# Attention softmax of the fused gate-and-attention phase: maximum subtraction folded into the exponential on ScalarE, and the order of VectorE's late steps

A Trainium2 kernel in raw Bass, reviewed for correctness before it was run.

## The reference

~~~python
import numpy as np
import jax
import jax.numpy as jnp
def _softmax(x, axis=-1):
    return jax.nn.softmax(x, axis=axis)
def _gelu(x):
    return jax.nn.gelu(x, approximate=True)
def _silu(x):
    return jax.nn.silu(x)
def _sigmoid(x):
    return jax.nn.sigmoid(x)
def _layernorm(x, axis=-1, eps=1e-05):
    m = jnp.mean(x, axis=axis, keepdims=True)
    v = jnp.var(x, axis=axis, keepdims=True)
    return (x - m) / jnp.sqrt(v + eps)
def _scatter_add(tgt, idx, src, axis=0):
    return tgt.at[idx].add(src)
def _segment_sum(src, seg, n):
    return jax.ops.segment_sum(src, seg, n)
kernel_name = 'mk_conv_preact_d4_conv_nchw512_r2_067964'
def setup_inputs(seed: int=0):
    np.random.seed(seed)
    _w = jnp.asarray
    def _rec_inputs():
        import jax
        import jax.numpy as jnp
        _gk = jax.random.key(seed)
        x = -0.0003957 + 1 * jax.random.normal(jax.random.fold_in(_gk, 1), (256, 256, 7, 7), jnp.float32)
        return x
    x = _rec_inputs()
    def _L0_conv_setup():
        import jax, jax.numpy as jnp
        from jax import lax
        import numpy as np
        NUM_CLASSES = 42871
        C = 256
        KH = KW = 1
        B = 256
        H = W = 7
        key = jax.random.key(seed)
        kx, kw = jax.random.split(key)
        x = jax.random.normal(kx, (B, C, H, W), dtype=jnp.float32)
        labels = jnp.arange(B, dtype=jnp.int64)
        weight = jax.random.normal(kw, (NUM_CLASSES, C, KH, KW), dtype=jnp.float32) * 0.02
        bias = jnp.zeros((NUM_CLASSES,), dtype=jnp.float32)
        return {'x': x, 'labels': labels, 'weight': weight, 'bias': bias}
    _L0_conv_all = _L0_conv_setup()
    _L0_conv_in = {k: v for k, v in _L0_conv_all.items() if k in ('labels', 'weight', 'bias')}
    del _L0_conv_all
    def _L1_conv_setup():
        import jax, jax.numpy as jnp
        import numpy as np
        DIM = 16
        EPS = 1e-15
        BN_EPS = 1e-05
        def _conv(x, w, groups=1):
            return jax.lax.conv_general_dilated(x, w, window_strides=(1, 1), padding='SAME', feature_group_count=groups, dimension_numbers=('NCHW', 'OIHW', 'NCHW'))
        key = jax.random.key(seed)
        ks = jax.random.split(key, 5)
        B, Cin, H, W = (8, 256, 32, 32)
        total_dim = 256
        C3 = 3 * total_dim
        x = jax.random.normal(ks[0], (B, Cin, H, W), dtype=jnp.float32)
        w_qkv = jax.random.normal(ks[1], (C3, Cin, 1, 1), dtype=jnp.float32) * 0.02
        w_dw = jax.random.normal(ks[2], (C3, 1, 5, 5), dtype=jnp.float32) * 0.02
        w_pw = jax.random.normal(ks[3], (C3, C3 // (3 * DIM), 1, 1), dtype=jnp.float32) * 0.02
        w_proj = jax.random.normal(ks[4], (256, 2 * total_dim, 1, 1), dtype=jnp.float32) * 0.02
        bn_gamma = jnp.ones((256,), jnp.float32)
        bn_beta = jnp.zeros((256,), jnp.float32)
        bn_mean = jnp.zeros((256,), jnp.float32)
        bn_var = jnp.ones((256,), jnp.float32)
        return {'x': x, 'w_qkv': w_qkv, 'w_dw': w_dw, 'w_pw': w_pw, 'w_proj': w_proj, 'bn_gamma': bn_gamma, 'bn_beta': bn_beta, 'bn_mean': bn_mean, 'bn_var': bn_var}
    _L1_conv_all = _L1_conv_setup()
    _L1_conv_in = {k: v for k, v in _L1_conv_all.items() if k in ('w_qkv', 'w_dw', 'w_pw', 'w_proj', 'bn_gamma', 'bn_beta', 'bn_mean', 'bn_var')}
    del _L1_conv_all
    def _L2_conv_setup():
        import jax, jax.numpy as jnp
        import numpy as np
        GROUPS = 32
        LOG_2PI = float(np.log(2.0 * np.pi))
        key = jax.random.key(seed)
        ks = jax.random.split(key, 5)
        b, c, h, w = (32, 256, 56, 56)
        g = GROUPS
        return {'x': jax.random.normal(ks[0], (b, c, h, w), dtype=jnp.float32), 'weight': jax.random.normal(ks[1], (1, g, 1, 1), dtype=jnp.float32), 'bias': jnp.ones((1, g, 1, 1), dtype=jnp.float32), 'one': jnp.ones((1, g, 1), dtype=jnp.float32), 'zero': jax.random.normal(ks[2], (1, g, 1), dtype=jnp.float32), 'theta': jax.random.uniform(ks[3], (1, 2, 1, 1), dtype=jnp.float32), 'scale': jnp.ones((1,), dtype=jnp.float32)}
    _L2_conv_all = _L2_conv_setup()
    _L2_conv_in = {k: v for k, v in _L2_conv_all.items() if k in ('weight', 'bias', 'one', 'zero', 'theta', 'scale')}
    del _L2_conv_all
    def _L3_conv_setup():
        import jax, jax.numpy as jnp
        import numpy as np
        B, C, H, W = (4, 256, 32, 32)
        CK = C // 8
        key = jax.random.key(seed)
        k1, k2, k3, k4, k5 = jax.random.split(key, 5)
        x = jax.random.normal(k1, (B, C, H, W), dtype=jnp.float32)
        Wq = jax.random.normal(k2, (CK, C), dtype=jnp.float32) * (1.0 / np.sqrt(C))
        Wk = jax.random.normal(k3, (CK, C), dtype=jnp.float32) * (1.0 / np.sqrt(C))
        Wv = jax.random.normal(k4, (C, C), dtype=jnp.float32) * (1.0 / np.sqrt(C))
        gamma = jax.random.normal(k5, (1,), dtype=jnp.float32)
        return {'x': x, 'Wq': Wq, 'Wk': Wk, 'Wv': Wv, 'gamma': gamma}
    _L3_conv_all = _L3_conv_setup()
    _L3_conv_in = {k: v for k, v in _L3_conv_all.items() if k in ('Wq', 'Wk', 'Wv', 'gamma')}
    del _L3_conv_all
    return {'x': x, 'L0_conv_labels': _L0_conv_in['labels'], 'L0_conv_weight': _L0_conv_in['weight'], 'L0_conv_bias': _L0_conv_in['bias'], 'L1_conv_w_qkv': _L1_conv_in['w_qkv'], 'L1_conv_w_dw': _L1_conv_in['w_dw'], 'L1_conv_w_pw': _L1_conv_in['w_pw'], 'L1_conv_w_proj': _L1_conv_in['w_proj'], 'L1_conv_bn_gamma': _L1_conv_in['bn_gamma'], 'L1_conv_bn_beta': _L1_conv_in['bn_beta'], 'L1_conv_bn_mean': _L1_conv_in['bn_mean'], 'L1_conv_bn_var': _L1_conv_in['bn_var'], 'L2_conv_weight': _L2_conv_in['weight'], 'L2_conv_bias': _L2_conv_in['bias'], 'L2_conv_one': _L2_conv_in['one'], 'L2_conv_zero': _L2_conv_in['zero'], 'L2_conv_theta': _L2_conv_in['theta'], 'L2_conv_scale': _L2_conv_in['scale'], 'L3_conv_Wq': _L3_conv_in['Wq'], 'L3_conv_Wk': _L3_conv_in['Wk'], 'L3_conv_Wv': _L3_conv_in['Wv'], 'L3_conv_gamma': _L3_conv_in['gamma']}
def reference(x, L0_conv_labels, L0_conv_weight, L0_conv_bias, L1_conv_w_qkv, L1_conv_w_dw, L1_conv_w_pw, L1_conv_w_proj, L1_conv_bn_gamma, L1_conv_bn_beta, L1_conv_bn_mean, L1_conv_bn_var, L2_conv_weight, L2_conv_bias, L2_conv_one, L2_conv_zero, L2_conv_theta, L2_conv_scale, L3_conv_Wq, L3_conv_Wk, L3_conv_Wv, L3_conv_gamma):
    import jax
    import jax.numpy as jnp
    def _L0_conv_ref(x, labels, weight, bias):
        import jax, jax.numpy as jnp
        from jax import lax
        import numpy as np
        NUM_CLASSES = 42871
        C = 256
        KH = KW = 1
        B = 256
        H = W = 7
        labels_unique = jnp.unique(labels, size=labels.shape[0], fill_value=0)
        w_sub = weight[labels_unique]
        b_sub = bias[labels_unique]
        logits = lax.conv_general_dilated(x, w_sub, window_strides=(1, 1), padding='VALID', dimension_numbers=('NCHW', 'OIHW', 'NCHW'))
        return logits + b_sub[None, :, None, None]
    def _L1_conv_ref(x, w_qkv, w_dw, w_pw, w_proj, bn_gamma, bn_beta, bn_mean, bn_var):
        import jax, jax.numpy as jnp
        import numpy as np
        DIM = 16
        EPS = 1e-15
        BN_EPS = 1e-05
        def _conv(x, w, groups=1):
            return jax.lax.conv_general_dilated(x, w, window_strides=(1, 1), padding='SAME', feature_group_count=groups, dimension_numbers=('NCHW', 'OIHW', 'NCHW'))
        qkv = _conv(x, w_qkv)
        C3 = qkv.shape[1]
        agg = _conv(_conv(qkv, w_dw, groups=C3), w_pw, groups=3 * DIM)
        qkv = jnp.concatenate([qkv, agg], axis=1)
        B, _, H, W = qkv.shape
        S = H * W
        qkv = qkv.reshape(B, -1, 3 * DIM, S)
        q, k, v = jnp.split(qkv, 3, axis=2)
        q = jax.nn.relu(q)
        k = jax.nn.relu(k)
        v = jnp.concatenate([v, jnp.ones_like(v[:, :, :1])], axis=2)
        vk = jnp.einsum('bhds,bhes->bhde', v, k)
        out = jnp.einsum('bhde,bhes->bhds', vk, q)
        out = out[:, :, :-1] / (out[:, :, -1:] + EPS)
        out = out.reshape(B, -1, H, W)
        y = _conv(out, w_proj)
        inv = bn_gamma / jnp.sqrt(bn_var + BN_EPS)
        y = y * inv[:, None, None] + (bn_beta - bn_mean * inv)[:, None, None]
        return y
    def _L2_conv_ref(x, weight, bias, one, zero, theta, scale):
        import jax, jax.numpy as jnp
        import numpy as np
        GROUPS = 32
        LOG_2PI = float(np.log(2.0 * np.pi))
        b, c, h, w = x.shape
        g = GROUPS
        cg = c // g
        hw = h * w
        bg = b * g
        v = x.reshape(bg, cg, hw)
        s = v.sum(axis=1)
        idx = jnp.argmax(s, axis=1)
        q_row = idx // w
        q_col = idx % w
        q_val = jnp.take_along_axis(v, idx[:, None, None], axis=2)[..., 0]
        sim_max = jnp.einsum('nc,ncs->ns', q_val, v)
        gap = v.mean(axis=2)
        sim_gap = jnp.einsum('nc,ncs->ns', gap, v)
        rows = jnp.arange(h, dtype=x.dtype)[:, None] * jnp.ones((1, w), dtype=x.dtype)
        cols = jnp.ones((h, 1), dtype=x.dtype) * jnp.arange(w, dtype=x.dtype)[None, :]
        pos = jnp.stack([rows, cols], axis=0)
        q_pos = jnp.stack([q_row, q_col], axis=1).astype(x.dtype)
        dist = jnp.abs(pos[None] - q_pos[:, :, None, None]) * theta
        sc = scale[0]
        gauss = jnp.exp(-0.5 * (dist / sc) ** 2 - jnp.log(sc) - 0.5 * LOG_2PI)
        D = gauss.mean(axis=1).reshape(b, g, hw)
        sim = sim_max.reshape(b, g, hw) * D * zero + sim_gap.reshape(b, g, hw) * one
        ctx = sim - sim.mean(axis=2, keepdims=True)
        std = jnp.std(sim, axis=2, keepdims=True, ddof=1) + 1e-05
        ctx = (ctx / std).reshape(b, g, h, w) * weight + bias
        gate = jax.nn.sigmoid(ctx)[:, :, None, :, :]
        gate = jnp.broadcast_to(gate, (b, g, cg, h, w)).reshape(b, c, h, w)
        return x * gate
    def _L3_conv_ref(x, Wq, Wk, Wv, gamma):
        import jax, jax.numpy as jnp
        import numpy as np
        B, C, H, W = (4, 256, 32, 32)
        CK = C // 8
        b, c, h, w = x.shape
        xf = x.reshape(b, c, h * w)
        f = jnp.einsum('oc,bcn->bon', Wq, xf)
        g = jnp.einsum('oc,bcn->bon', Wk, xf)
        hh = jnp.einsum('oc,bcn->bon', Wv, xf)
        scores = jnp.einsum('bki,bkj->bij', f, g)
        beta = jax.nn.softmax(scores, axis=1)
        o = jnp.einsum('bci,bij->bcj', hh, beta)
        out = gamma[0] * o + xf
        return out.reshape(b, c, h, w)
    def _gn(v, G=32, eps=1e-05):
        B_, C_, H_, W_ = v.shape
        g = v.reshape(B_, G, C_ // G, H_, W_)
        m = jnp.mean(g, axis=(2, 3, 4), keepdims=True)
        s = jnp.var(g, axis=(2, 3, 4), keepdims=True)
        return ((g - m) / jnp.sqrt(s + eps)).reshape(v.shape)
    def _ln_c(v, eps=1e-06):
        m = jnp.mean(v, axis=1, keepdims=True)
        s = jnp.var(v, axis=1, keepdims=True)
        return (v - m) / jnp.sqrt(s + eps)
    def _ln_t(v, eps=1e-05):
        m = jnp.mean(v, axis=-1, keepdims=True)
        s = jnp.var(v, axis=-1, keepdims=True)
        return (v - m) / jnp.sqrt(s + eps)
    def _to_tokens(v):
        B_, C_, H_, W_ = v.shape
        return v.reshape(B_, C_, H_ * W_).transpose(0, 2, 1)
    def _from_tokens(t, like):
        B_, C_, H_, W_ = like.shape
        return t.transpose(0, 2, 1).reshape(B_, C_, H_, W_)
    x = x + _L0_conv_ref(_gn(x), L0_conv_labels, L0_conv_weight, L0_conv_bias)
    x = x + _L1_conv_ref(_gn(x), L1_conv_w_qkv, L1_conv_w_dw, L1_conv_w_pw, L1_conv_w_proj, L1_conv_bn_gamma, L1_conv_bn_beta, L1_conv_bn_mean, L1_conv_bn_var)
    x = x + _L2_conv_ref(_gn(x), L2_conv_weight, L2_conv_bias, L2_conv_one, L2_conv_zero, L2_conv_theta, L2_conv_scale)
    x = x + _L3_conv_ref(_gn(x), L3_conv_Wq, L3_conv_Wk, L3_conv_Wv, L3_conv_gamma)
    return x
_drawn_inputs = setup_inputs
def setup_inputs(seed=0):
    import zlib
    import numpy as np
    out = dict(_drawn_inputs(seed))
    spreads = {'L0_conv_bias': (0.0, 0.1),
     'L1_conv_bn_gamma': (1.0, 0.6),
     'L1_conv_bn_beta': (0.0, 0.1),
     'L1_conv_bn_mean': (0.0, 0.1),
     'L1_conv_bn_var': (1.0, 0.6),
     'L2_conv_bias': (1.0, 0.6),
     'L2_conv_one': (1.0, 0.6)}
    factors = {'L1_conv_w_dw': 28.992, 'L1_conv_w_pw': 27.904, 'L2_conv_theta': 88.44}
    for name, (base, spread) in spreads.items():
        noise = np.random.default_rng([zlib.crc32(name.encode()), seed]).standard_normal(out[name].shape)
        drawn = base * np.exp(spread * noise) if base else spread * noise
        out[name] = jnp.asarray(drawn.astype(out[name].dtype))
    for name, factor in factors.items():
        out[name] = (out[name] * factor).astype(out[name].dtype)
    return out
~~~

## The kernel before

This version passed the check below.

Parts that the change does not touch are left out, as marked.

~~~python
C = 256
HW = 7
S = HW * HW
NB = 16
YB = HW * NB
COLS = S * NB
HALF = COLS // 2
KT = C // 128
GS = 8
D = 16
MT = 6
TAPS = 5
PR = 2 * S
HC = 4
VC = 2 * D + 1
VO = 128 + 8
QP = NB // 4
XC = HW * D
BIG = 1e30
def pair_of(ap, b):
    return ap.rearrange("p (r b) -> p b r", b=8)[:, b, :]
def settle(eng, met):
    eng.sem_inc(met, 1)
def setup_phase(nc, bass, mybir, ins, W, n_classes):
    from contextlib import ExitStack
    f32, i32 = mybir.dt.float32, mybir.dt.int32
    ALU = mybir.AluOpType
    AX = mybir.AxisListType
    ctx = ExitStack()
    with ctx:
        def sb(name, shape, dt=f32):
            return ctx.enter_context(nc.sbuf_tensor(name, shape, dt))
        def ps(name, shape):
            return ctx.enter_context(nc.psum_tensor(name, shape, f32))
        def sem(name):
            return ctx.enter_context(nc.semaphore(name))
# ... lines 37 to 105 left out
        def _(v):
# ... lines 107 to 145 left out
            link(v.tensor_tensor(bn_t[:, :], bn[:, 2, :], W["bn_scale"][:, :], ALU.mult))
            link(v.tensor_tensor(W["bn_shift"][:, :], bn[:, 1, :], bn_t[:, :], ALU.subtract))
            for g in range(0, conv_split, 8):
                conv_product(v, g)
# ... lines 150 to 172 left out
        def _(pool):
# ... lines 174 to 180 left out
            for u in range(KT):
                at = bass.IndirectOffsetOnAxis(ap=index[:, u:u + 1], axis=0)
                pool.indirect_dma_start(rows[:, u, :], None, ins["weight"], at).then_inc(gathered, 16)
                pool.indirect_dma_start(W["b_sub"][:, u:u + 1], None, ins["bias"], at).then_inc(gathered, 16)
            pool.wait_ge(tapped, HW * TAPS)
            for g in range(conv_split, 48, 8):
                conv_product(pool, g)
            pool.wait_ge(gathered, 64)
def layer_one_phase(nc, bass, mybir, ins, W, x2_out, fwd, back, chunks):
    from contextlib import ExitStack
    f32 = mybir.dt.float32
    ALU = mybir.AluOpType
    ACT = mybir.ActivationFunctionType
    AX = mybir.AxisListType
    ctx = ExitStack()
    with ctx:
        def sb(name, shape):
            return ctx.enter_context(nc.sbuf_tensor(name, shape, f32))
        def ps(name, shape):
            return ctx.enter_context(nc.psum_tensor(name, shape, f32))
        def sem(name):
            return ctx.enter_context(nc.semaphore(name))
# ... lines 203 to 209 left out
        cy = sb("cy", [XC, 2, 8, YB])
        kT = sb("kT", [PR, 2, 2, 128])
        vT = sb("vT", [PR, 2, 2, 2, HC, VC])
        vk = sb("vk", [128, 2, 2, 2, VO])
        rden = sb("rden", [128, 2, 8])
# ... lines 215 to 252 left out
        UN = 4 * QP
        ORDER = (1, 2, 0, 4, 5, 3)
        CONV_AT = {0: (0,), 1: (1,), 2: (2,), 3: (3,), 4: (4,), 5: (5,), 6: (6,), 8: (7,), 9: (8,), 10: (9,),
                   11: (10, 11)}
        PE_AHEAD = {3.25: [("stat", 0)], 5: [("stat", 1)], 7: [("layer0", 0)], 7.5: [("layer0", 1)],
                    8: [("layer0", 2)], 8.5: [("layer0", 3)], 9.5: [("stat", 2)], 11.25: [("stat", 3)]}
        V_AHEAD = {2: [("sum", 0)], 3.5: [("centre", 0)], 4: [("square_sum", 0)], 5: [("var", 0)],
# ... lines 260 to 262 left out
        A_AHEAD = {3.5: 0, 10: 1}
        PROJ_AT = {7: 0, 12: 1, 15: 2}
        STEPS = UN + 3
        QKV_AT = {14: ((0, 1), ()), 15: ((), (2, 3)), 16: ((4, 5), (6, 7)), 17: ((8,), (9,)), 18: ((10,), (11,))}
# ... lines 267 to 325 left out
        def pe_turn(pe, it, u):
# ... lines 327 to 334 left out
            for pr in range(2):
                for i, tile in enumerate((kt, vt)):
                    rows = pair_of(qkv[:, tile, :], 2 * w + pr)
                    mm = pe.transpose(p_t[0:PR, pr, 128 * i:128 * i + 128], rows, W["ident"][:, :])
            mm.then_inc(t_mm, 1)
        def pe_vk(pe, it, u):
# ... lines 341 to 425 left out
        def v_norm(v, it, k, what):
# ... lines 427 to 436 left out
            elif what == "centre":
# ... lines 438 to 445 left out
                v.tensor_tensor(by_position(z[:, :, :]), by_position(src[:, :, :]),
                                over_positions(mean[:, :, :]), ALU.subtract).then_inc(centred, 1)
            elif what == "square_sum":
                v.wait_ge(squared, n + 1)
# ... lines 450 to 534 left out
        def a_turn(a, it, u):
            a.wait_ge(t_mm, UN * it + u + 1)
            wait(a, vk_mm, UN * it + u - 1)
            a.activation(kT[:, u % 2, :, :], p_t[0:PR, :, 0:128], ACT.Relu).then_inc(k_ev, 1)
            for i in range(2):
                a.activation(vT[:, u % 2, :, i, :, 0:2 * D],
                             p_t[0:PR, :, 128:256].rearrange("r q (c n) -> r q c n", c=HC), ACT.Copy,
                             scale=W["image_of"][:, i:i + 1]).then_inc(v_ev, 1)
        def a_out(a, it, u):
# ... lines 544 to 666 left out
        def _(v):
            for n in range(2):
                for pr in range(2):
                    v.tensor_copy(vT[:, n, pr, :, :, 2 * D:VC].rearrange("p i c o -> p i (c o)"),
                                  W["image_of"][:, :].unsqueeze(2).to_broadcast([PR, 2, HC])).then_inc(ones_ok, 1)
            v.memset(p_out[:, :, :], 1.0).then_inc(ones_ok, 1)
            v.memset(p_ot[:, :, :], 0.0).then_inc(ones_ok, 1)
# ... lines 674 to 699 left out
def gate_and_attention_phase(nc, bass, mybir, W, x2, out, ins, chunks):
    from contextlib import ExitStack
    f32 = mybir.dt.float32
    ALU = mybir.AluOpType
    ACT = mybir.ActivationFunctionType
    AX = mybir.AxisListType
    ctx = ExitStack()
    G = C // GS
    GR = 2 * G
    BH = NB // 2
    with ctx:
        def sb(name, shape):
            return ctx.enter_context(nc.sbuf_tensor(name, shape, f32))
        def ps(name, shape):
            return ctx.enter_context(nc.psum_tensor(name, shape, f32))
        def sem(name):
            return ctx.enter_context(nc.semaphore(name))
        x = [sb("x2", [128, KT, COLS]), sb("x3", [128, KT, COLS])]
        x2_gate = sb("x2_gate", [128, KT, COLS])
        x3_attend = sb("x3_attend", [128, KT, COLS])
        x4 = sb("x4", [128, KT, COLS])
        zc = [sb("zc2", [128, KT, COLS]), sb("zc3", [128, KT, COLS])]
        z = [sb("z2", [128, KT, COLS]), sb("z3", [128, KT, COLS])]
        sq = [sb("sq2", [128, KT, COLS]), sb("sq3", [128, KT, COLS])]
        stat = [sb("stat2", [128, KT * NB]), sb("stat3", [128, KT * NB])]
        mean = [sb("mean2", [128, KT, NB]), sb("mean3", [128, KT, NB])]
        var = [sb("var2", [128, KT * NB]), sb("var3", [128, KT * NB])]
        rstd = [sb("rstd2", [128, KT, NB]), sb("rstd3", [128, KT, NB])]
        prod = sb("prod", [128, KT, COLS])
        gapped = sb("gapped", [128, KT, COLS])
        sel = sb("sel", [128, KT, G])
        spread = sb("spread", [GR, KT, 128])
        hot_exact = ctx.enter_context(nc.sbuf_tensor("hot_exact", [GR, HALF], mybir.dt.bfloat16))
        spread_exact = ctx.enter_context(nc.sbuf_tensor("spread_exact", [GR, KT, 128], mybir.dt.bfloat16))
        countdown = sb("countdown", [GR, HALF])
        ruler = sb("ruler", [GR, HW * BH])
        s_sb = sb("s_sb", [GR, HALF])
        hot = sb("hot", [GR, HALF])
        best = sb("best", [GR, BH])
        last = sb("last", [GR, BH])
        idx = sb("idx", [GR, BH])
        row = sb("row", [GR, BH])
        col = sb("col", [GR, BH])
        dist = sb("dist", [GR, 2, HW * BH])
        dist2 = sb("dist2", [GR, 2, HW * BH])
        gauss = sb("gauss", [GR, 2, HW * BH])
        dsum = sb("dsum", [GR, HALF])
        gap_sim = sb("gap_sim", [GR, HALF])
        sim = sb("sim", [GR, HALF])
        simsq = sb("simsq", [GR, HALF])
        gate = sb("gate", [GR, HALF])
        ssum = sb("ssum", [GR, BH])
        smean = sb("smean", [GR, BH])
        ssq = sb("ssq", [GR, BH])
        svar = sb("svar", [GR, BH])
        sstd = sb("sstd", [GR, BH])
        sinv = sb("sinv", [GR, BH])
        qv = sb("qv", [128, KT, NB])
        gapc = sb("gapc", [128, KT * NB])
        gapm = sb("gapm", [128, KT, NB])
        half_par = sb("half_par", [GR, 2])
        half_zero = sb("half_zero", [GR, 1])
        inv_scale = sb("inv_scale", [GR, 1])
        log_norm = sb("log_norm", [GR, 1])
        f_sb = sb("f_sb", [G + 2, COLS])
        g_sb = sb("g_sb", [G + 2, COLS])
        hh = sb("hh", [PR, 8, C])
        sc = sb("sc", [PR, 2, 4, PR])
        smx = sb("smx", [PR, 2, 4])
        ssm = sb("ssm", [PR, 2, 4])
        srec = sb("srec", [PR, 2, 4])
        beta = sb("beta", [PR, 2, 4, PR])
        p_wide = ps("p_wide", [128, 2, 512])
        p_group = ps("p_group", [128, 2, 512])
        p_a = ps("p_a", [128, 2, 512])
        p_b = ps("p_b", [128, 2, 512])
        p_rows = [p_wide, p_group]
        names = """x_in xg_in stored consts met_sp met_g params logged
            sum2 g_mm2 mean2 centred2 squared2 var2 rstd2 z2 sum3 g_mm3 mean3 centred3 squared3 var3 rstd3 z3
            s_mm s_ev best at_best counted last hot gapc gapm gapped hot_mm idx row col apart dist dist2 gauss
            picked qv prod gap_mm gap_ev sim_mm dsum sim_max sim ssum smean sim_centred sim_squared ssq svar
            sstd sstd_eps sinv context tanh gate_mm gated x3
            fg_mm fg_ev score_mm smx shifted exp hh_mm hh_ev ssm srec probs bt_mm bt_ev o_mm x3_kept x3z x4_ok""".split()
        sems = {name: sem("p2_" + name) for name in names}
        def done(ins_, name):
            return ins_.then_inc(sems[name], 1)
        def wait(eng, name, count):
            if not isinstance(count, int) or count > 0:
                eng.wait_ge(sems[name], count)
        def by_image(ap):
            return ap.rearrange("p t (s b) -> p t b s", b=NB)
        def by_position(ap):
            return ap.rearrange("p t (s b) -> p t s b", b=NB)
        def over_positions(ap):
            return ap.unsqueeze(2).to_broadcast([128, KT, S, NB])
        def g_image(ap):
            return ap.rearrange("g (s b) -> g b s", b=BH)
        def g_position(ap):
            return ap.rearrange("g (s b) -> g s b", b=BH)
        def g_over(ap):
            return ap.unsqueeze(1).to_broadcast([GR, S, BH])
        def by_half(ap):
            return ap.rearrange("p (s i b) -> p i s b", i=2, b=BH)
        def rows_by_half(t):
            return p_rows[t][:, :, 0:HALF].rearrange("p i (s b) -> p i s b", b=BH)
        loads = [(sel[:, :, :], ins["c_sel"]), (spread[:, :, :], ins["c_spread"]),
                 (countdown[:, :], ins["c_countdown"]), (ruler[:, :], ins["c_ruler"]),
                 (g_sb[G:G + 2, :], ins["c_pair_g"]), (f_sb[G:G + 2, :], ins["c_pair_f"])]
        def v_sum(v, it, k):
            if k == 0:
                v.wait_ge(sems["x_in"], 16 * (it + 1))
            else:
                wait(v, "x3", it + 1)
            wait(v, f"g_mm{k + 2}", 2 * it)
            done(v.tensor_reduce(stat[k][:, :], by_image(x[k][:, :, :]), AX.X, ALU.add), f"sum{k + 2}")
        def v_mean(v, it, k):
            wait(v, f"g_mm{k + 2}", 2 * it + 1)
            wait(v, f"centred{k + 2}", it)
            done(v.tensor_scalar(mean[k][:, :, :].rearrange("p t b -> p (t b)"), p_wide[:, k, 0:KT * NB],
                                 1.0 / (GS * S), None, ALU.mult), f"mean{k + 2}")
        def v_centre(v, it, k):
            wait(v, f"mean{k + 2}", it + 1)
            wait(v, f"z{k + 2}", it)
            done(v.tensor_tensor(by_position(zc[k][:, :, :]), by_position(x[k][:, :, :]),
                                 over_positions(mean[k][:, :, :]), ALU.subtract), f"centred{k + 2}")
            if k == 0:
                wait(v, "gapm", it)
                done(v.scalar_tensor_tensor(gapc[:, :], stat[0][:, :], 1.0 / S,
                                            mean[0][:, :, :].rearrange("p t b -> p (t b)"),
                                            ALU.mult, ALU.subtract), "gapc")
        def v_square_sum(v, it, k):
            wait(v, f"squared{k + 2}", it + 1)
            if k == 0:
                wait(v, "gapc", it + 1)
            done(v.tensor_reduce(stat[k][:, :], by_image(sq[k][:, :, :]), AX.X, ALU.add), f"sum{k + 2}")
        def v_var(v, it, k):
            wait(v, f"g_mm{k + 2}", 2 * it + 2)
            done(v.tensor_scalar(var[k][:, :], p_wide[:, k, 0:KT * NB], 1.0 / (GS * S), 1e-5,
                                 ALU.mult, ALU.add), f"var{k + 2}")
        def v_scale(v, it, k):
            wait(v, f"rstd{k + 2}", it + 1)
            if k == 0:
                wait(v, "gated", 4 * it)
            else:
                wait(v, "hh_mm", 8 * it)
                wait(v, "x3z", it)
            done(v.tensor_tensor(by_position(z[k][:, :, :]), by_position(zc[k][:, :, :]),
                                 over_positions(rstd[k][:, :, :]), ALU.mult), f"z{k + 2}")
# ... lines 848 to 866 left out
        def v_dist(v, it):
# ... lines 868 to 877 left out
            for k, at in enumerate((row, col)):
                done(v.tensor_tensor(dist[:, k, :].rearrange("g (y b) -> g y b", b=BH),
                                     ruler[:, :].rearrange("g (y b) -> g y b", b=BH),
                                     at[:, :].unsqueeze(1).to_broadcast([GR, HW, BH]), ALU.subtract), "apart")
            wait(v, "apart", 2 * it + 2)
            for k in range(2):
                done(v.tensor_scalar(dist[:, k, :], dist[:, k, :], W["theta"][:, k:k + 1], None, ALU.mult), "dist")
        def v_picked(v, it):
            for t in range(KT):
                wait(v, "hot_mm", 2 * it + t + 1)
                done(v.tensor_tensor(by_half(prod[:, t, :]), by_half(z[0][:, t, :]), rows_by_half(t),
                                     ALU.mult), "picked")
            wait(v, "picked", 2 * it + 2)
            v_then(v, it, v.tensor_reduce(qv[:, :, :], by_image(prod[:, :, :]), AX.X, ALU.add), "qv")
            done(v.tensor_tensor(by_position(prod[:, :, :]), by_position(z[0][:, :, :]),
                                 over_positions(qv[:, :, :]), ALU.mult), "prod")
        def v_dsum(v, it):
            wait(v, "gauss", it + 1)
            done(v.tensor_tensor(
                dsum[:, :].rearrange("g (x y b) -> g x y b", x=HW, y=HW),
                gauss[:, 0, :].rearrange("g (y b) -> g y b", b=BH).unsqueeze(1).to_broadcast([GR, HW, HW, BH]),
                gauss[:, 1, :].rearrange("g (x b) -> g x b", b=BH).unsqueeze(2).to_broadcast([GR, HW, HW, BH]),
                ALU.add), "dsum")
        def v_sim(v, it):
            wait(v, "dsum", it + 1)
            wait(v, "sim_mm", it + 1)
            v_then(v, it, v.scalar_tensor_tensor(sim[:, :], p_group[0:GR, 0, 0:HALF], half_zero[:, 0:1],
                                                 dsum[:, :], ALU.mult, ALU.mult), "sim_max")
            wait(v, "gap_ev", it + 1)
            v_then(v, it, v.tensor_tensor(sim[:, :], sim[:, :], gap_sim[:, :], ALU.add), "sim")
            v_then(v, it, v.tensor_reduce(ssum[:, :], g_image(sim[:, :]), AX.X, ALU.add), "ssum")
            v_then(v, it, v.tensor_scalar(smean[:, :], ssum[:, :], 1.0 / S, None, ALU.mult), "smean")
            done(v.tensor_tensor(g_position(sim[:, :]), g_position(sim[:, :]), g_over(smean[:, :]),
                                 ALU.subtract), "sim_centred")
        def v_spread_of_sim(v, it):
            wait(v, "sim_squared", it + 1)
            v_then(v, it, v.tensor_reduce(ssq[:, :], g_image(simsq[:, :]), AX.X, ALU.add), "ssq")
            done(v.tensor_scalar(svar[:, :], ssq[:, :], 1.0 / (S - 1), None, ALU.mult), "svar")
        def v_context(v, it):
            wait(v, "sstd", it + 1)
            v_then(v, it, v.tensor_scalar(sstd[:, :], sstd[:, :], 1e-5, None, ALU.add), "sstd_eps")
            v_then(v, it, v.reciprocal(sinv[:, :], sstd[:, :]), "sinv")
            done(v.tensor_tensor(g_position(sim[:, :]), g_position(sim[:, :]), g_over(sinv[:, :]),
                                 ALU.mult), "context")
        def v_x3(v, it):
            for t in range(KT):
                wait(v, "gate_mm", 2 * it + t + 1)
                if t == 0:
                    wait(v, "sim_mm", it + 1)
                for i in range(2):
                    done(v.scalar_tensor_tensor(by_half(prod[:, t, :])[:, i], rows_by_half(t)[:, i], 1.0,
                                                by_half(z[0][:, t, :])[:, i], ALU.add, ALU.mult), "gated")
            wait(v, "gated", 4 * it + 4)
            v.wait_ge(sems["xg_in"], 16 * (it + 1))
            wait(v, "centred3", it)
            wait(v, "x3_kept", it)
            done(v.scalar_tensor_tensor(x[1][:, :, :], prod[:, :, :], 0.5, x2_gate[:, :, :],
                                        ALU.mult, ALU.add), "x3")
        scores = p_a[0:PR, :, 0:4 * PR].rearrange("r h (q n) -> r h q n", q=4)
        def over(ap):
            return ap.unsqueeze(3).to_broadcast([PR, 2, 4, PR])
        def v_shift(v, it):
            wait(v, "score_mm", 2 * it + 2)
            v_then(v, it, v.tensor_reduce(smx[:, :, :], scores, AX.X, ALU.max), "smx")
            wait(v, "bt_mm", 2 * it)
            done(v.tensor_tensor(sc[:, :, :, :], scores, over(smx[:, :, :]), ALU.subtract), "shifted")
        def v_probs(v, it):
            wait(v, "exp", it + 1)
            v_then(v, it, v.tensor_reduce(ssm[:, :, :], sc[:, :, :, :], AX.X, ALU.add), "ssm")
            v_then(v, it, v.reciprocal(srec[:, :, :], ssm[:, :, :]), "srec")
            done(v.tensor_tensor(sc[:, :, :, :], sc[:, :, :, :], over(srec[:, :, :]), ALU.mult), "probs")
        def v_x4(v, it, m):
            wait(v, "x3z", it + 1)
            for h in range(2):
                wait(v, "o_mm", 4 * it + 2 * m + h + 1)
                dst = x4[:, m, :].rearrange("p (r b) -> p b r", b=8)[:, 4 * h:4 * h + 4, :]
                done(v.scalar_tensor_tensor(dst, (p_a, p_b)[m][:, h, 0:4 * PR].rearrange("p (b r) -> p b r", b=4),
                                            W["gamma"][:, 0:1], dst, ALU.mult, ALU.add), "x4_ok")
        def v_body(v, intake, norm2, gate, norm3, attend):
            def run(step, chunk, *more):
                if chunk is not None:
                    step(v, chunk, *more)
            run(v_sum, norm3, 1)
            run(v_hot, gate)
            run(v_mean, norm3, 1)
            run(v_mean, norm2, 0)
            run(v_centre, norm3, 1)
            run(v_picked, gate)
            run(v_centre, norm2, 0)
            run(v_square_sum, norm3, 1)
            run(v_dist, gate)
            run(v_var, norm3, 1)
            run(v_shift, attend)
            run(v_dsum, gate)
            run(v_sim, gate)
            run(v_spread_of_sim, gate)
            run(v_square_sum, norm2, 0)
            run(v_context, gate)
            run(v_var, norm2, 0)
            run(v_probs, attend)
            run(v_sum, intake, 0)
            run(v_x3, gate)
            run(v_scale, norm2, 0)
            run(v_gap, norm2)
            run(v_x4, attend, 0)
            run(v_scale, norm3, 1)
            run(v_x4, attend, 1)
        def pe_stat(pe, it, k, n):
            wait(pe, f"sum{k + 2}", 2 * it + n + 1)
            if n == 1:
                wait(pe, f"mean{k + 2}", it + 1)
            else:
                wait(pe, f"var{k + 2}", it)
            done(pe.matmul(p_wide[:, k, 0:KT * NB], W["mask8"][:, :], stat[k][:, :], start=True, stop=True),
                 f"g_mm{k + 2}")
        def pe_rows_read(pe, it, name, count):
            wait(pe, name, KT * count * it + count)
        def pe_sums_read(pe, it, k, name):
            wait(pe, f"{name}{k + 2}", it + 1)
        def pe_group_sum(pe, src, name):
            for t in range(KT):
                for i in range(2):
                    mm = pe.matmul(p_group[G * i:G * i + G, 0, 0:HALF], sel[:, t, :], by_half(src[:, t, :])[:, i],
                                   start=(t == 0), stop=(t == KT - 1))
            done(mm, name)
        def pe_spread(pe, sel_rows, src, t, name):
            for i in range(2):
                mm = pe.matmul(p_rows[t][:, i, 0:HALF], sel_rows[G * i:G * i + G, t, :],
                               src[G * i:G * i + G, :], start=True, stop=True)
            done(mm, name)
        def pe_sums(pe, it):
            wait(pe, "z2", it + 1)
            wait(pe, "gated", 4 * it)
            pe_group_sum(pe, z[0], "s_mm")
        def pe_gap(pe, it):
            wait(pe, "gapped", it + 1)
            wait(pe, "s_ev", it + 1)
            pe_group_sum(pe, gapped, "gap_mm")
        def pe_hot(pe, it):
            wait(pe, "hot", it + 1)
            for t in range(KT):
                if t == 1:
                    wait(pe, "gap_ev", it + 1)
                pe_spread(pe, spread_exact, hot_exact, t, "hot_mm")
        def pe_sim(pe, it):
            wait(pe, "prod", it + 1)
            pe_group_sum(pe, prod, "sim_mm")
        def pe_gate(pe, it):
            wait(pe, "tanh", it + 1)
            for t in range(KT):
                if t == 1:
                    wait(pe, "sim_max", it + 1)
                pe_spread(pe, spread, gate, t, "gate_mm")
        def pe_fg(pe, it):
            wait(pe, "z3", it + 1)
            wait(pe, "x4_ok", 4 * it - 2)
            for t in range(KT):
                for h in range(2):
                    mm = pe.matmul(p_a[2 * G * h:2 * G * h + 2 * G, 0, 0:HALF], W["wqk"][:, t, :],
                                   z[1][:, t, HALF * h:HALF * h + HALF], start=(t == 0), stop=(t == KT - 1))
            done(mm, "fg_mm")
        def pe_scores(pe, it):
            wait(pe, "fg_ev", 4 * it + 4)
            for h in range(2):
                for q in range(4):
                    f, g = (pair_of(t[:, :], 4 * h + q) for t in (f_sb, g_sb))
                    mm = pe.matmul(p_a[0:PR, h, PR * q:PR * q + PR], g, f, start=True, stop=True)
                done(mm, "score_mm")
        def pe_hh(pe, it, n):
            wait(pe, "z3", it + 1)
            if n < 2:
                wait(pe, "x4_ok", 4 * it)
            else:
                wait(pe, "hh_ev", 4 * it + n - 1)
            for q in range(2):
                for t in range(KT):
                    mm = pe.matmul(p_b[0:PR, n % 2, C * q:C * q + C], pair_of(z[1][:, t, :], 2 * n + q),
                                   W["wv"][:, t, :], start=(t == 0), stop=(t == KT - 1))
                done(mm, "hh_mm")
        def pe_turn(pe, it):
            wait(pe, "probs", it + 1)
            for h in range(2):
                wait(pe, "hh_ev", 4 * it + 3 + h)
                for q in range(4):
                    mm = pe.transpose(p_b[0:PR, h, PR * q:PR * q + PR], sc[:, h, q, :], W["ident"][0:PR, 0:PR])
                done(mm, "bt_mm")
        def pe_out(pe, it, m):
            for h in range(2):
                wait(pe, "bt_ev", 2 * it + h + 1)
                for q in range(4):
                    mm = pe.matmul((p_a, p_b)[m][:, h, PR * q:PR * q + PR],
                                   hh[:, 4 * h + q, 128 * m:128 * m + 128], beta[:, h, q, :],
                                   start=True, stop=True)
                done(mm, "o_mm")
        def pe_body(pe, intake, norm2, gate, norm3, attend):
            def run(step, chunk, *more):
                if chunk is not None:
                    step(pe, chunk, *more)
            run(pe_fg, attend)
            run(pe_gap, gate)
            run(pe_stat, norm3, 1, 0)
            run(pe_stat, norm2, 0, 0)
            run(pe_sums_read, norm3, 1, "mean")
            run(pe_sums_read, norm2, 0, "mean")
            run(pe_hot, gate)
            run(pe_scores, attend)
            run(pe_hh, attend, 0)
            run(pe_sim, gate)
            run(pe_rows_read, gate, "picked", 1)
            run(pe_stat, norm3, 1, 1)
            run(pe_hh, attend, 1)
            run(pe_hh, attend, 2)
            run(pe_stat, norm2, 0, 1)
            run(pe_sums_read, norm3, 1, "var")
            run(pe_sums_read, norm2, 0, "var")
            run(pe_gate, gate)
            run(pe_hh, attend, 3)
            run(pe_turn, attend)
            run(pe_out, attend, 0)
            run(pe_sums, norm2)
            run(pe_out, attend, 1)
            run(pe_rows_read, gate, "gated", 2)
        def a_square(a, it, k):
            wait(a, f"centred{k + 2}", it + 1)
            done(a.activation(sq[k][:, :, :], zc[k][:, :, :], ACT.Square), f"squared{k + 2}")
        def a_keep(a, it):
            wait(a, "x3", it + 1)
            wait(a, "x3z", it)
            done(a.activation(x3_attend[:, :, :], x[1][:, :, :], ACT.Copy), "x3_kept")
        def a_sums(a, it):
            wait(a, "s_mm", it + 1)
            done(a.activation(s_sb[:, :], p_group[0:GR, 0, 0:HALF], ACT.Copy), "s_ev")
        def a_gap(a, it):
            wait(a, "gap_mm", it + 1)
            done(a.activation(gap_sim[:, :], p_group[0:GR, 0, 0:HALF], ACT.Copy,
                              scale=W["g_par"][:, 2:3]), "gap_ev")
        def a_gauss(a, it):
            wait(a, "dist", 2 * it + 2)
            done(a.activation(dist2[:, :, :], dist[:, :, :], ACT.Square, scale=inv_scale[:, 0:1]), "dist2")
            wait(a, "dist2", it + 1)
            done(a.activation(gauss[:, :, :], dist2[:, :, :], ACT.Exp, scale=-0.5, bias=log_norm[:, 0:1]), "gauss")
        def a_sim_square(a, it):
            wait(a, "sim_centred", it + 1)
            done(a.activation(simsq[:, :], sim[:, :], ACT.Square), "sim_squared")
        def a_tanh(a, it):
            wait(a, "context", it + 1)
            wait(a, "gate_mm", 2 * it)
            done(a.activation(gate[:, :], sim[:, :], ACT.Tanh, scale=half_par[:, 0:1], bias=half_par[:, 1:2]), "tanh")
        def a_fg(a, it):
            wait(a, "fg_mm", it + 1)
            wait(a, "score_mm", 2 * it)
            for h in range(2):
                for k, dst in enumerate((f_sb, g_sb)):
                    done(a.activation(dst[0:G, HALF * h:HALF * h + HALF], p_a[2 * G * h + G * k:2 * G * h + G * k + G, 0, 0:HALF],
                                      ACT.Copy), "fg_ev")
        def a_exp(a, it):
            wait(a, "shifted", it + 1)
            done(a.activation(sc[:, :, :, :], sc[:, :, :, :], ACT.Exp), "exp")
        def a_hh(a, it, n):
            wait(a, "hh_mm", 8 * it + 2 * n + 2)
            if n == 0:
                wait(a, "o_mm", 4 * it)
            done(a.activation(hh[:, 2 * n:2 * n + 2, :], p_b[0:PR, n % 2, :].rearrange("r (q c) -> r q c", q=2),
                              ACT.Copy), "hh_ev")
        def a_beta(a, it):
            for h in range(2):
                wait(a, "bt_mm", 2 * it + h + 1)
                done(a.activation(beta[:, h, :, :], p_b[0:PR, h, 0:4 * PR].rearrange("r (q n) -> r q n", q=4),
                                  ACT.Copy), "bt_ev")
        def a_body(a, intake, norm2, gate, norm3, attend):
            def run(step, chunk, *more):
                if chunk is not None:
                    step(a, chunk, *more)
            run(a_fg, attend)
            run(a_gap, gate)
            run(a_keep, norm3)
            run(a_square, norm3, 1)
            run(a_hh, attend, 0)
            run(a_square, norm2, 0)
            run(a_gauss, gate)
            run(a_exp, attend)
            run(a_hh, attend, 1)
            run(a_hh, attend, 2)
            run(a_sim_square, gate)
            run(a_tanh, gate)
            run(a_hh, attend, 3)
            run(a_beta, attend)
            run(a_sums, norm2)
        def g_root(g, it, k):
            wait(g, f"var{k + 2}", it + 1)
            wait(g, f"z{k + 2}", it)
            if k == 0:
                wait(g, "gapm", it)
            settle(g, sems["met_g"])
            done(g.tensor_tensor(rstd[k][:, :, :].rearrange("p t b -> p (t b)"), var[k][:, :], W["minus_half"][:, :],
                                 ALU.pow), f"rstd{k + 2}")
        def g_gapped(g, it):
            wait(g, "gapm", it + 1)
            wait(g, "gap_mm", it)
            done(g.tensor_tensor(by_position(gapped[:, :, :]), by_position(z[0][:, :, :]),
                                 over_positions(gapm[:, :, :]), ALU.mult), "gapped")
        def g_x3z(g, it):
            wait(g, "z3", it + 1)
            wait(g, "x3_kept", it + 1)
            wait(g, "stored", 16 * it)
            done(g.tensor_tensor(x4[:, :, :], x3_attend[:, :, :], z[1][:, :, :], ALU.add), "x3z")
        def g_deviation(g, it):
            wait(g, "svar", it + 1)
            done(g.tensor_tensor(sstd[:, :], svar[:, :], W["plus_half"][:, :], ALU.pow), "sstd")
        def g_body(g, intake, norm2, gate, norm3, attend):
            def run(step, chunk, *more):
                if chunk is not None:
                    step(g, chunk, *more)
            run(g_x3z, attend)
            run(g_root, norm3, 1)
            run(g_deviation, gate)
            run(g_root, norm2, 0)
# ... lines 1195 to 1203 left out
        def sp_store(sp, it):
            wait(sp, "x4_ok", 4 * it + 4)
            settle(sp, sems["met_sp"])
            sp.dma_start(out[it], x4[:, :, :]).then_inc(sems["stored"], 16)
        def sp_body(sp, intake, norm2, gate, norm3, attend):
            def run(step, chunk):
                if chunk is not None:
                    step(sp, chunk)
            run(sp_load_gate, gate)
            run(sp_load, intake)
            run(sp_store, attend)
        def bodies(eng, body):
            def peeled(first, end):
# ... lines 1217 to 1254 left out
def program(nc, ins, out, chunks, n_classes):
# ... lines 1256 to 1259 left out
    x2 = nc.dram_tensor("x2_scratch", (chunks, 128, KT, COLS), f32, kind="Internal").ap()
    fwd = nc.dram_tensor("qkv_scratch", (MT, 128, COLS), f32, kind="Internal").ap()
    back = nc.dram_tensor("agg_scratch", (MT, XC, 8, YB), f32, kind="Internal").ap()
    ctx = ExitStack()
    with ctx:
        W = {}
        for name, shape in (
            ("w_qkv", [128, KT, 3 * C]), ("w_proj", [128, 4, C]), ("wv", [128, KT, C]), ("wqk", [128, KT, 64]),
            ("w_sub", [128, KT, C]), ("b_sub", [128, KT]), ("mask8", [128, 128]), ("mask_vo", [128, VO]),
            ("ident", [128, 128]), ("image_of", [PR, 2]), ("bn_scale", [128, KT]), ("bn_shift", [128, KT]),
            ("g_par", [64, 4]), ("theta", [64, 3]), ("gamma", [128, 1]),
            ("minus_half", [128, KT * NB]), ("plus_half", [64, NB // 2]),
        ):
            W[name] = ctx.enter_context(nc.sbuf_tensor(name, shape, f32))
        with nc.sbuf_tensor("conv", [XC, 48, TAPS * XC], f32) as conv:
# ... lines 1275 to 1278 left out
def constants():
# ... lines 1280 to 1282 left out
    xo = np.arange(XC) // D
    s = np.arange(PR) % 2
    i = np.arange(COLS) % NB // 8
    xs, ys = np.divmod(np.arange(S), HW)
    g = np.arange(32)
    return {
# ... lines 1289 to 1296 left out
        "c_spread": (16 * np.arange(KT)[None, :, None] + p[None, None] // GS == np.tile(g, 2)[:, None, None]).astype(f),
# ... lines 1298 to 1302 left out
def kernel(x, L0_conv_labels, L0_conv_weight, L0_conv_bias, L1_conv_w_qkv, L1_conv_w_dw, L1_conv_w_pw,
# ... lines 1304 to 1327 left out
    arrays = {
        "x": contiguous(x.reshape(chunks, NB, KT, 128, HW, HW).transpose(0, 3, 2, 5, 4, 1).reshape(chunks, 128, KT, COLS)),
        "labels": np.asarray(L0_conv_labels), "weight": np.asarray(L0_conv_weight).reshape(n_classes, C),
        "bias": np.asarray(L0_conv_bias).reshape(n_classes, 1),
        "w_qkv": contiguous(w_qkv), "w_pw": contiguous(w_pw), "w_dw": contiguous(w_dw), "w_proj": contiguous(w_proj),
        "wv": contiguous(wv), "wqk": contiguous(wqk),
# ... lines 1334 to 1336 left out
        "g_par": contiguous(np.tile(np.stack([np.asarray(a).reshape(32) for a in (
# ... lines 1338 to 1343 left out
    ins = {n: nc.dram_tensor("in_" + n, a.shape, mybir.dt.from_np(a.dtype), kind="ExternalInput").ap()
           for n, a in arrays.items()}
    out = nc.dram_tensor("out", (chunks, 128, KT, COLS), mybir.dt.float32, kind="ExternalOutput").ap()
# ... lines 1347 to 1351 left out
~~~

## The change

The change removes VectorE's full-width subtraction of the row maximum from the attention scores. VectorE now only reduces the maxima and negates them into a small tile. ScalarE then evaluates `Exp` straight from the PSUM scores with the negated maximum as a per-partition bias, in one instruction per pair of images. VectorE also scales the next chunk's norm before it adds the first half of the attention output, so that the next chunk's operand is ready earlier.

~~~diff
--- before.py
+++ after.py
@@ -765,8 +765,9 @@
         g_sb = sb("g_sb", [G + 2, COLS])
         hh = sb("hh", [PR, 8, C])
         sc = sb("sc", [PR, 2, 4, PR])
         smx = sb("smx", [PR, 2, 4])
+        neg_max = sb("neg_max", [PR, 2, 4])
         ssm = sb("ssm", [PR, 2, 4])
         srec = sb("srec", [PR, 2, 4])
         beta = sb("beta", [PR, 2, 4, PR])
         p_wide = ps("p_wide", [128, 2, 512])
@@ -778,9 +779,9 @@
             sum2 g_mm2 mean2 centred2 squared2 var2 rstd2 z2 sum3 g_mm3 mean3 centred3 squared3 var3 rstd3 z3
             s_mm s_ev best at_best counted last hot gapc gapm gapped hot_mm idx row col apart dist dist2 gauss
             picked qv prod gap_mm gap_ev sim_mm dsum sim_max sim ssum smean sim_centred sim_squared ssq svar
             sstd sstd_eps sinv context tanh gate_mm gated x3
-            fg_mm fg_ev score_mm smx shifted exp hh_mm hh_ev ssm srec probs bt_mm bt_ev o_mm x3_kept x3z x4_ok""".split()
+            fg_mm fg_ev score_mm smx neg_max exp hh_mm hh_ev ssm srec probs bt_mm bt_ev o_mm x3_kept x3z x4_ok""".split()
         sems = {name: sem("p2_" + name) for name in names}
         def done(ins_, name):
             return ins_.then_inc(sems[name], 1)
         def wait(eng, name, count):
@@ -935,15 +936,15 @@
                                         ALU.mult, ALU.add), "x3")
         scores = p_a[0:PR, :, 0:4 * PR].rearrange("r h (q n) -> r h q n", q=4)
         def over(ap):
             return ap.unsqueeze(3).to_broadcast([PR, 2, 4, PR])
-        def v_shift(v, it):
+        def v_max(v, it):
             wait(v, "score_mm", 2 * it + 2)
             v_then(v, it, v.tensor_reduce(smx[:, :, :], scores, AX.X, ALU.max), "smx")
-            wait(v, "bt_mm", 2 * it)
-            done(v.tensor_tensor(sc[:, :, :, :], scores, over(smx[:, :, :]), ALU.subtract), "shifted")
+            wait(v, "exp", 8 * it)
+            done(v.tensor_scalar(neg_max[:, :, :], smx[:, :, :], -1.0, None, ALU.mult), "neg_max")
         def v_probs(v, it):
-            wait(v, "exp", it + 1)
+            wait(v, "exp", 8 * it + 8)
             v_then(v, it, v.tensor_reduce(ssm[:, :, :], sc[:, :, :, :], AX.X, ALU.add), "ssm")
             v_then(v, it, v.reciprocal(srec[:, :, :], ssm[:, :, :]), "srec")
             done(v.tensor_tensor(sc[:, :, :, :], sc[:, :, :, :], over(srec[:, :, :]), ALU.mult), "probs")
         def v_x4(v, it, m):
@@ -966,9 +967,9 @@
             run(v_centre, norm2, 0)
             run(v_square_sum, norm3, 1)
             run(v_dist, gate)
             run(v_var, norm3, 1)
-            run(v_shift, attend)
+            run(v_max, attend)
             run(v_dsum, gate)
             run(v_sim, gate)
             run(v_spread_of_sim, gate)
             run(v_square_sum, norm2, 0)
@@ -978,10 +979,10 @@
             run(v_sum, intake, 0)
             run(v_x3, gate)
             run(v_scale, norm2, 0)
             run(v_gap, norm2)
+            run(v_scale, norm3, 1)
             run(v_x4, attend, 0)
-            run(v_scale, norm3, 1)
             run(v_x4, attend, 1)
         def pe_stat(pe, it, k, n):
             wait(pe, f"sum{k + 2}", 2 * it + n + 1)
             if n == 1:
@@ -1130,10 +1131,13 @@
                 for k, dst in enumerate((f_sb, g_sb)):
                     done(a.activation(dst[0:G, HALF * h:HALF * h + HALF], p_a[2 * G * h + G * k:2 * G * h + G * k + G, 0, 0:HALF],
                                       ACT.Copy), "fg_ev")
         def a_exp(a, it):
-            wait(a, "shifted", it + 1)
-            done(a.activation(sc[:, :, :, :], sc[:, :, :, :], ACT.Exp), "exp")
+            wait(a, "neg_max", it + 1)
+            wait(a, "bt_mm", 2 * it)
+            for h in range(2):
+                for q in range(4):
+                    done(a.activation(sc[:, h, q, :], scores[:, h, q, :], ACT.Exp, bias=neg_max[:, h, q:q + 1]), "exp")
         def a_hh(a, it, n):
             wait(a, "hh_mm", 8 * it + 2 * n + 2)
             if n == 0:
                 wait(a, "o_mm", 4 * it)
~~~

## The check

The check is the build for the chip, then a run in the instruction-level simulator with its race detector on. The run must end, and the outputs must be finite and agree with the reference within bounds. The ways it can end:

A. it passes
B. a data race: two accesses to the same memory (SBUF, PSUM or DRAM) that nothing orders, a PSUM bank conflict among them
C. a semaphore race: a wait that different increments can meet, or an increment or clear that is not ordered with a wait and can change what the wait sees
D. deadlock or hang: instructions wait on each other for ever, whether the build finds the cycle, the simulator stops, or the run times out
E. NaN or inf turns up in an output or on the way
F. wrong values: finite, but they differ from the reference by more than the check allows
G. a read of memory that was never written or still holds another tile's data, or an access out of bounds
H. the build refuses the kernel: no space, an operand or instruction that the hardware rules do not allow, or a check of the builder such as low-precision accumulation
I. the chip stops the program with an error

## The review, before the run

**Scores in `p_a` now have a second reader, so this comes first.** `pe_scores` writes both banks. `v_max` reads them after `wait(v, "score_mm", 2 * it + 2)`. ScalarE reads them after `wait(a, "neg_max", it + 1)`. The `neg_max` instruction follows the `smx` reduction through `v_then`, so the VectorE read has ended before ScalarE touches the same banks.

The next write to `p_a` is `pe_out` with m=0, behind `bt_ev`. That chain runs back through `a_beta`, `bt_mm`, `pe_turn`'s `probs` wait and `v_probs`, which waits for `exp` at `8 * it + 8`. All eight reads end before the overwrite. `pe_fg` of the following chunk waits for `x4_ok` at `4 * it - 2`, later still. The matmuls issued in between go to other PSUM tensors, such as `p_b`, `p_wide` and `p_group`. No bank is shared in time.

**`sc`.** The writer is now ScalarE. The last reader of the old contents is the transpose in `pe_turn`, covered by `wait(a, "bt_mm", 2 * it)`. VectorE's own accesses in `v_probs` precede `probs`, and so precede that transpose. The eight slices `sc[:, h, q, :]` are disjoint and cover the tile.

**`neg_max` and `smx`.** `wait(v, "exp", 8 * it)` holds the rewrite of `neg_max` until the previous chunk's eight activations finish. `smx` is rewritten only after the earlier negation has gone through ScalarE and back through `exp`.

**Counts.** `exp` rises by 2 × 4 = 8 per chunk, all from ScalarE in order. The waits are 8·it and 8·it+8: chunk 0 skips the first and needs 8, chunk 1 needs 8 and then 16. Over 16 chunks it ends at 128, below the 256 that `stored` already reaches. `neg_max` rises once per chunk. `shifted` is gone from the name list and from all shown code.

**The moved `v_scale(norm3)` deserves the least trust.** For norm3 chunk c, with attention on c−1, it waits for `rstd3` c+1, `hh_mm` 8c and `x3z` c.
- `pe_hh(attend, 3)` gives the last `hh_mm`. It stands after `pe_gate` on TensorE and needs `tanh`, `sim_max`, the `var` values and `hh_ev`. VectorE has already issued everything those depend on, and none needs this chunk's `x4_ok`.
- `g_x3z(c-1)` needs `stored` 16(c−1), which is the previous body's store.
- `g_root` needs `var3`, which `v_var` produced earlier in the body.

No cycle appears. The overwritten `z[1]` was read by `pe_fg` and `pe_hh` (covered by `hh_mm`) and by `g_x3z` (covered by `x3z`). `v_x4` reads `x4`, PSUM and `gamma`, not `z[1]`.

An earlier `z3` lets `pe_fg` and `g_x3z` of chunk c move sooner. `pe_fg` still has its own `x4_ok` wait for the m=0 readers of `p_a`, and `g_x3z` still waits for `stored` 16c before it writes `x4`.

**ScalarE order.** `a_exp` precedes `a_hh(1)`, as before. Its new `bt_mm` wait concerns the previous chunk, so it adds no cycle.

**Shapes and rules.** `neg_max[:, h, q:q + 1]` is [98, 1] and starts at partition 0 like the input and output. The Trainium skill's page on ScalarE gives `func(scale * in + bias)` with per-partition pointer biases, and the PSUM page allows ScalarE reads there. The matmuls write all 4 × 98 = 392 columns that are read in each bank. The new tile takes 32 bytes per partition.

**Numerics.** The reduction runs over the free axis and gives one maximum per partition, half and pair, which is what the bias supplies. The exponent is at most about zero. Masked entries stay finite and large negative, as with the old subtraction. The sum and division are unchanged.

**What remains open.** The omitted loop driver might mention the old semaphore or hold a count of `exp` per trip. The added register expressions, such as `8 * it`, have precedents in `hh_mm`.

Chances: A 93%, B 2%, C 1%, D 1%, E 0.5%, F 1%, G 0.5%, H 1%, I 0%.

Forecast: A

## The result

The version passed the check.

## Why

The version passed, so what follows says which lines carry the order. Neither a rerun with a line taken out nor a failed earlier try is shown, so every slip named here is not run.

**The score banks in `p_a`.** VectorE used to read them twice; now VectorE reads them once and ScalarE eight times. `v_max` starts behind `wait(v, "score_mm", 2 * it + 2)`, so both halves are written. The `neg_max` instruction depends on `smx`, and `a_exp` begins with `wait(a, "neg_max", it + 1)`. ScalarE therefore meets a bank that VectorE has finished with. The next writer is `pe_out` with m=0. It waits for `bt_ev`, which follows `bt_mm`, which follows `probs`, which follows `wait(v, "exp", 8 * it + 8)`.

**The count of `exp`.** The semaphore now rises 2 × 4 = 8 times per chunk. Chunk 0 needs 8 before `v_probs` reads `sc`, and chunk 1 needs 16. Had the old `it + 1` stayed, chunk 0 would have passed after one slice, with up to seven slices of `sc` not yet written.

**The overwrite of `sc` and `neg_max`.** Two waits that the change adds guard these (the one on `bt_mm` moved over from VectorE's `v_shift`), and both repeat something their engine has already waited for. ScalarE's `a_beta` for the previous chunk waited for `bt_mm` up to 2·it, the same value as `wait(a, "bt_mm", 2 * it)`. VectorE's `v_probs` for the previous chunk waited for `exp` at 8·it, the same value as the wait in `v_max`. They are harmless, and by this reading the order would hold without them.

**The moved `v_scale`.** This is the subtler half. Before the change, `z3` rose after `v_x4(attend, 0)` on the same in-order engine, so, taking VectorE's instructions to finish in order, `z3` alone implied that the m=0 readers of `p_a` were done. After the move it no longer does. The order now rests on `wait(pe, "x4_ok", 4 * it - 2)` in `pe_fg`. For chunk c that is 4(c−1) + 2, both halves of m=0 of the chunk before. Without that line, `pe_fg` could write bank 0 of `p_a` while `v_x4` still reads it. The rewrite of `x4` by `g_x3z` is held by `wait(g, "stored", 16 * it)`, which needs the previous store and so all of that chunk's `x4_ok`.

**No cycle.** In VectorE's order `v_scale(norm3)` stands before `v_x4(attend, 0)`, and on TensorE `pe_hh(attend, 3)` stands before `pe_turn` and `pe_out`. `v_scale` waits for that last `hh_mm`. To reach it, TensorE needs from VectorE only steps that VectorE issues before `v_scale`, and nothing from `v_x4` of the same chunk.

**Numbers.** `Exp` with bias −max computes the same exponent as the subtraction did. The maximum is taken over the free axis, giving one value per partition and per (h, q), which is the shape of `neg_max[:, h, q:q + 1]`. The sum and reciprocal are unchanged. A bias of `smx` without the negation would have given exp(score + max) and no protection against overflow.

**Not settled.** The bodies of `v_then` and of the loop driver are left out, so their part is inferred from the pass. Whether the change is faster is not shown.

## On a chip

The Trainium skill's page on PSUM says that two engines on one bank and quadrant at once raise an error on the chip, reads against reads included; the code keeps VectorE's reduction and ScalarE's eight reads apart through `neg_max`. The accuracy of the chip's `Exp` table on these scores and any gain in time are left open, since no chip run is shown.

## The review in hindsight

The forecast was right. Two steps decided it: the `exp` count of 8 per chunk set against 8·it + 8, and the chain from `pe_out` back through `bt_ev`, `bt_mm` and `probs` to all eight reads of `p_a`. The check for a cycle through `v_scale(norm3)` and `pe_hh(attend, 3)` was also worked through rather than assumed.

Two points could have been sharper. The review says that `wait(v, "exp", 8 * it)` "holds the rewrite of `neg_max`", but `v_probs` of the previous chunk has already waited for that same value on the same engine. The `bt_mm` wait in `a_exp` is likewise covered by `a_beta`.

The review also notes that `pe_fg` "still has its own `x4_ok` wait" without saying why that line gained weight. The move removed an order that `z3` used to imply, and the line went from a repeat to the only guard in the printed code. That was the strongest reason for calling the moved step the least trusted place.

## What to carry to other kernels

When one instruction is split into several that raise the same semaphore, recompute every wait on it for the first and the second trip. When a step moves earlier on an in-order engine, list what its semaphore used to imply about the steps it now overtakes, and find an explicit wait for each. When a PSUM reader moves to another engine, order it against the last writer, the remaining reader and the next writer of the bank.
